# A change to a kernel

A Trainium2 kernel in Tile. Each change is traced through the code before it is run; then its result is given, and at the end why.

## The inputs

From the reference program:

~~~python
kernel_name = 'mk_decoder_preln_d1_seqx_r4_683c66'
~~~

The reference program's inputs, by name, type and shape:

~~~text
x: float32 [32, 128, 256]
ctx_1024: float32 [32, 128, 256]
L0_attn_Wq: float32 [256, 256]
L0_attn_bq: float32 [256]
L0_attn_Wk: float32 [256, 256]
L0_attn_bk: float32 [256]
L0_attn_Wv: float32 [256, 256]
L0_attn_bv: float32 [256]
L0_attn_Wo: float32 [256, 256]
L0_attn_bo: float32 [256]
L0_xattn_Wq: float32 [256, 256]
L0_xattn_Wk: float32 [256, 256]
L0_xattn_Wv: float32 [256, 256]
L0_ffn_w1_w: float32 [1024, 256]
L0_ffn_w1_s: float32 [1024]
L0_ffn_w2_w: float32 [1024, 256]
L0_ffn_w2_s: float32 [1024]
L0_ffn_h1_w: float32 [1024, 1024]
L0_ffn_h1_s: float32 [1024]
L0_ffn_h2_w: float32 [1024, 1024]
L0_ffn_h2_s: float32 [1024]
L0_ffn_w3_w: float32 [256, 1024]
L0_ffn_w3_s: float32 [256]
~~~

## The kernel

This version passes the check below.

~~~python
from contextlib import ExitStack
import concourse.bass as bass
import concourse.tile as tile
from concourse import mybir
from concourse.bass import ts
from concourse.masks import make_identity, make_upper_triangular
from concourse._compat import with_exitstack
F32 = mybir.dt.float32
I32 = mybir.dt.int32
F32R = mybir.dt.float32r
AF = mybir.ActivationFunctionType
ALU = mybir.AluOpType
AX = mybir.AxisListType
PSUM = bass.MemoryType.PSUM
P = 128
B, S, D = 32, 128, 256
H, HD = 16, 16
HID = 1024
DC = D // P
HC = HID // P
NB = 4
TB = NB * S
NBLK = B // NB
NPAIR = B // 2
SKEW = 3
G = 4
VW = 2 * HD
LN_EPS = 1e-5
ATTN_EPS = 1e-6
A_TAGS = {"xna", "xTa", "e", "r", "ka", "qa2", "at0", "at1", "fa", "oa", "oT"}
ORDERED = {getattr(mybir.EngineType, n) for n in ("PE", "Activation", "DVE", "Pool")}
NEWTON = 3
RSQRT_SEED = 1597463007.0
FFN_SLICES = (
    [(m, k, HID) for m in (0, 1) for k in range(DC)]
    + [(m, k, HID) for m in (2, 3) for k in range(HC)]
    + [(4, k, D) for k in range(HC)]
)
QK_SCALE = 0.25
@with_exitstack
def decoder_block_kernel(
    ctx: ExitStack,
    tc: tile.TileContext,
    x: bass.AP,
    ctxT: bass.AP,
    wattn: bass.AP,
    w1T: bass.AP,
    w2T: bass.AP,
    h1T: bass.AP,
    h2T: bass.AP,
    w3T: bass.AP,
    cols: bass.AP,
    rows: bass.AP,
    out: bass.AP,
):
    nc = tc.nc
    const = ctx.enter_context(tc.tile_pool(name="const", bufs=1))
    xpool = ctx.enter_context(tc.tile_pool(name="xpool", bufs=1))
    tiny = ctx.enter_context(tc.tile_pool(name="tiny", bufs=1))
    small = ctx.enter_context(tc.tile_pool(name="small", bufs=4))
    col = const.tile([P, cols.shape[1]], F32, name="col")
    flags = const.tile([P, 2 * len(FFN_SLICES)], F32, name="flags")
    ident = const.tile([P, P], F32, name="ident")
    make_identity(nc, ident)
    causal = const.tile([P, P], F32, name="causal")
    make_upper_triangular(nc, causal, val=1.0, diag=True)
    warm = tiny.tile([P, 1], F32, name="warm")
    nc.vector.memset(warm, 0.0)
    nc.scalar.activation(warm, warm, AF.Exp)
    nc.scalar.dma_start(out=col, in_=cols)
    C_PAR, C_PARS, C_BQ, C_BK, C_W1, C_W2, C_H1, C_H2 = 0, 2, 4, 6, 8, 16, 24, 32
    row = const.tile([P, 3, D], F32, name="row")
    xs = [xpool.tile([P, 2, D], F32, tag=f"x{n}", name=f"x{n}") for n in range(NPAIR)]
    def batch(b):
        return xs[b // 2][:, b % 2, :]
    W1, W2, H1 = (
        const.tile([P, w.shape[0] // P, w.shape[1]], F32R, name=n) for n, w in (("W1", w1T), ("W2", w2T), ("H1", h1T))
    )
    nc.gpsimd.memset(flags, 0.0)
    nmean3 = tiny.tile([P, B], F32, name="nmean3")
    rstd3 = tiny.tile([P, B], F32, name="rstd3")
    def load(n, dst):
        which, k, width = FFN_SLICES[n]
        nc.gpsimd.dma_start(out=dst[:, k, :], in_=(w1T, w2T, h1T, h2T, w3T)[which][ts(k, P), :])
    def again(raws, n):
        which, k, width = FFN_SLICES[n]
        pieces = []
        for h in range(0, width, TB):
            cols = slice(h, min(h + TB, width))
            raw = raws()[:, : cols.stop - h]
            nc.sync.dma_start(out=raw, in_=(w1T, w2T, h1T, h2T, w3T)[which][ts(k, P), cols])
            pieces.append((raw, cols))
        return n, pieces
    def test(dst, n, pieces):
        for raw, cols in pieces:
            flag = 2 * n + cols.start // TB
            nc.vector.scalar_tensor_tensor(
                raw, raw, 1.0, dst[:, FFN_SLICES[n][1], cols].bitcast(F32), ALU.mult, ALU.not_equal,
                accum_out=flags[:, flag : flag + 1],
            )
    def pair_stats(n, nmean, rstd):
        mv = small.tile([P, 2, 2], F32, tag="mv", name="mv")
        for j in range(2):
            st = small.tile([P, 6], F32, tag="st", name="st")
            nc.vector.bn_stats(out=st, in_=xs[n][:, j, :])
            nc.vector.bn_aggr(out=mv[:, j, :], in_=st)
        nc.vector.tensor_scalar(nmean, mv[:, :, 0], -1.0, None, ALU.mult)
        v = small.tile([P, 2], F32, tag="v", name="v")
        nc.vector.tensor_scalar(v, mv[:, :, 1], LN_EPS, None, ALU.add)
        nc.vector.tensor_scalar(rstd.bitcast(I32), v.bitcast(I32), -0.5, RSQRT_SEED, ALU.mult, ALU.add)
        hv = small.tile([P, 2], F32, tag="hv", name="hv")
        nc.vector.tensor_scalar(hv, v, -0.5, None, ALU.mult)
        t = small.tile([P, 2], F32, tag="t", name="t")
        for _ in range(NEWTON):
            nc.gpsimd.tensor_tensor(t, rstd, rstd, ALU.mult)
            nc.gpsimd.tensor_tensor(t, t, hv, ALU.mult)
            nc.gpsimd.tensor_scalar(t, t, 1.5, None, ALU.add)
            nc.gpsimd.tensor_tensor(rstd, rstd, t, ALU.mult)
    X_TAGS = [f"r{i}" for i in range(4)]
    S_TAGS = [f"r{i}" for i in range(4, 20)]
    G_TAGS = X_TAGS + ["r20"] + [f"l{i}" for i in range(11)]
    hid, psum = {}, {}
    def ffn_bank(name):
        return psum["pool"].tile([P, TB], F32, tag=psum["tag"], name=name)
    def temporary(tag, name, bufs, width=TB):
        return hid["r"].tile([P, width], F32, tag=tag, name=name, bufs=bufs)
    def split(t, name, tags, engine=nc.gpsimd):
        high, low = (
            hid[tag[0]].tile([P, TB], F32R, tag=tag, name=f"{name}{part}", bufs=1)
            for tag, part in zip(tags, "hl")
        )
        (engine.copy if engine is nc.scalar else engine.tensor_copy)(high, t)
        nc.vector.tensor_tensor(low, t, high.bitcast(F32), ALU.subtract)
        return high, low
    def ffn_input(blk, res):
        xns = []
        for j in range(NB):
            b = blk * NB + j
            xn = temporary("xn", "xn", 4, D)
            nc.vector.tensor_scalar(
                xn, batch(b), nmean3[:, b : b + 1], rstd3[:, b : b + 1], ALU.add, ALU.mult
            )
            xns.append(xn)
        pts = []
        for c in range(DC):
            pt = ffn_bank("pt")
            for j in range(NB):
                nc.tensor.transpose(pt[:, ts(j, S)], xns[j][:, ts(c, P)], ident)
            pts.append(pt)
        yield
        for c in range(DC):
            res.append(split(pts[c], "x", X_TAGS[2 * c : 2 * c + 2], nc.scalar))
    def hidden(w, src, c):
        pp = ffn_bank("ph")
        for k, parts in enumerate(src):
            for part in range(2):
                nc.tensor.matmul(
                    pp,
                    lhsT=w[:, k, ts(c, P)],
                    rhs=parts[part],
                    start=(k == 0 and part == 0),
                    stop=(k == len(src) - 1 and part == 1),
                )
        return pp
    def ffn_gate(src, c, res):
        one, two = hidden(W1, src, c), hidden(W2, src, c)
        yield
        sil = temporary("sil", "sil", 2)
        nc.scalar.activation(sil, one, AF.Silu, scale=col[:, C_W1 + c : C_W1 + c + 1])
        t = temporary("h", "hs", 3)
        nc.vector.scalar_tensor_tensor(t, two, col[:, C_W2 + c : C_W2 + c + 1], sil, ALU.mult, ALU.mult)
        res.append(split(t, "s", S_TAGS[2 * c : 2 * c + 2]))
    def ffn_gelu(w, src, c, c_scale, tags, res):
        pp = hidden(w, src, c)
        yield
        t = temporary("h", "hg", 3)
        nc.scalar.activation(t, pp, AF.Gelu, scale=col[:, c_scale + c : c_scale + c + 1])
        res.append(split(t, "g", tags[2 * c : 2 * c + 2]))
    def whole(parts):
        for _ in parts:
            pass
    late = [n for n, (which, _, _) in enumerate(FFN_SLICES) if which > 2]
    edge = ctx.enter_context(tc.tile_pool(name="edge", bufs=1, side="right"))
    edge.tile([P, 120], F32, name="edge")
    right, left, ffn = ctx.enter_context(ExitStack()), ExitStack(), ctx.enter_context(ExitStack())
    with left, tc.manual_schedule(engines=ORDERED):
        def pool(stack, name, bufs, **kw):
            return stack.enter_context(tc.tile_pool(name=name, bufs=bufs, **kw))
        wb, att_b = pool(left, "wb", 1, side="left"), pool(left, "att_b", 2, side="left")
        wa, att_a = pool(right, "wa", 1, side="right"), pool(right, "att_a", 2, side="right")
        stages = pool(right, "stages", 2, side="right")
        ps_s = pool(left, "ps_s", 1, space=PSUM)
        ps_m = pool(left, "ps_m", 4, space=PSUM)
        psum.update(pool=ps_m, tag="m")
        def buffer(shape, dtype, tag, name, **kw):
            side = att_a if tag in A_TAGS else att_b
            return side.tile(shape, dtype, tag=tag, name=name, **kw)
        WA = wa.tile([P, 4, DC, D], F32, name="WA")
        WB = wb.tile([P, 3, DC, D], F32, name="WB")
        loads = iter(range(NPAIR))
        def load_x(count):
            for _, n in zip(range(count), loads):
                nc.sync.dma_start(out=xs[n], in_=x[2 * n : 2 * n + 2].rearrange("b s d -> s b d"))
        def load_w(queue, n):
            queue.dma_start(
                out=WA[:, n] if n < 4 else WB[:, n - 4], in_=wattn[n].rearrange("(c p) o -> p c o", p=P)
            )
        cT0 = buffer([P, DC, 2 * S], F32, tag="cT", name="cT")
        load_x(1)
        load_w(nc.scalar, 6)
        nc.sync.dma_start(out=cT0, in_=ctxT[:, : 2 * S].rearrange("(c p) t -> p c t", p=P))
        load_w(nc.scalar, 5)
        load_w(nc.sync, 0)
        load_w(nc.scalar, 1)
        load_x(1)
        load_w(nc.sync, 2)
        nc.sync.dma_start(out=row, in_=rows.partition_broadcast(P))
        load_w(nc.sync, 3)
        load_x(2)
        load_w(nc.sync, 4)
        load_x(NPAIR)
        WQ, WK, WV, WO = (WA[:, n] for n in range(4))
        XQ, XK, XV = (WB[:, n] for n in range(3))
        va, vb = (
            [side.tile([P, 2, H, VW], F32, name=f"{name}{n}") for n in range(2)]
            for side, name in ((wa, "va"), (wb, "vb"))
        )
        zs = [wb.tile([P, G, 32], F32, name=f"z{n}") for n in range(2)]
        sel = tiny.tile([P, 4], F32, name="sel")
        ones = wb.tile([P, P], F32R, name="ones")
        def fill(v):
            nc.gpsimd.memset(v[:, :, :, HD:], 1.0)
        def constants():
            for z in zs:
                nc.gpsimd.memset(z, 0.0)
            nc.vector.tensor_reduce(
                sel, ident.rearrange("p (g u i) -> p i g u", g=G, i=4)[:, :, :, 0:2], AX.XY, ALU.add
            )
            nc.vector.tensor_scalar(ones, ident, 0.0, 1.0, ALU.mult, ALU.add)
        def bank(name):
            return ps_m.tile([P, 4, S], F32, tag="m", name=name)
        def scores_banks(name):
            return [ps_s.tile([P, 2, 4, S], F32, tag=f"s{u}", name=f"{name}{u}") for u in range(2)]
        def normed_pair(n, nmean, rstd, tag):
            xns = []
            for j in range(2):
                xn = buffer([P, D], F32, tag=tag, name=tag, bufs=4)
                nc.gpsimd.tensor_scalar(
                    xn, xs[n][:, j, :], nmean[:, j : j + 1], rstd[:, j : j + 1], ALU.add, ALU.mult
                )
                xns.append(xn)
            return xns
        def transposed_pair(xns, tag):
            pt = bank("pt").rearrange("p a s -> p (a s)").rearrange("p (c j s) -> p c j s", c=DC, j=2)
            for j in range(2):
                for c in range(DC):
                    nc.tensor.transpose(pt[:, c, j, :], xns[j][:, ts(c, P)], ident)
            xT = buffer([P, DC, 2 * S], F32, tag=tag, name=tag, bufs=1)
            nc.scalar.copy(xT.rearrange("p c t -> p (c t)"), pt.rearrange("p c j s -> p (c j s)"))
            return xT
        def project(w, src):
            pp = bank("pp").rearrange("p a s -> p (a s)").rearrange("p (c t) -> p c t", c=DC)
            for c in range(DC):
                for d in range(DC):
                    nc.tensor.matmul(
                        pp[:, c, :], lhsT=w[:, d, ts(c, P)], rhs=src[:, d, :], start=(d == 0), stop=(d == DC - 1)
                    )
            return pp
        def token_major(pp, w, src):
            for d in range(DC):
                nc.tensor.matmul(pp, lhsT=src[:, d, :], rhs=w[:, d, :], start=(d == 0), stop=(d == DC - 1))
            return pp
        def values(w, src):
            pp = bank("pv").rearrange("p a s -> p (a s)").rearrange("p (j o) -> p j o", j=2)
            for j in range(2):
                token_major(pp[:, j, :], w, src[:, :, ts(j, S)])
            return pp.rearrange("p j (h e) -> p j h e", e=HD)
        def masked(src, c0, tag):
            two = buffer([P, DC, 2, 2 * S], F32, tag=tag, name=tag)
            for par in range(2):
                nc.gpsimd.tensor_scalar(
                    two[:, :, par, :], src, col[:, c0 + par : c0 + par + 1], 0.0, ALU.mult, ALU.add
                )
            return two
        def scores(sc, loaded, streamed, j, c, start, stop):
            for g in range(G):
                nc.tensor.matmul(
                    sc[g // 2][:, g % 2, 2 * c : 2 * c + 2, :],
                    lhsT=loaded[32 * g : 32 * g + 32, c, ts(j, S)],
                    rhs=streamed[32 * g : 32 * g + 32, c, :, ts(j, S)],
                    start=start,
                    stop=stop,
                )
        def weighted(weights, v, tag):
            pf = bank("pf")
            for i in range(4):
                for g in range(G):
                    nc.tensor.matmul(
                        pf[32 * g : 32 * g + 32, i, :],
                        lhsT=v[:, 4 * i + g, :],
                        rhs=weights[g // 2][:, g % 2, i, :],
                        start=True,
                        stop=True,
                    )
            f = buffer([P, 4, S], F32, tag=tag, name=tag)
            nc.scalar.copy(f, pf)
            return f
        def divided(f, add, tag):
            po = bank("po")
            for i in range(4):
                nc.tensor.transpose(po[:, i, :], f[:, i, :], ident)
            po = po.rearrange("p i (g w) -> p (i g) w", w=VW)
            rden = small.tile([P, H], F32, tag="rden", name="rden", bufs=2)
            if add:
                nc.vector.tensor_scalar(rden, po[:, :, HD], add, None, ALU.add)
                nc.vector.reciprocal(rden, rden)
            else:
                nc.vector.reciprocal(rden, po[:, :, HD])
            o = buffer([P, D], F32, tag=tag, name=tag)
            nc.vector.tensor_tensor(
                o.rearrange("p (h e) -> p h e", e=HD),
                po[:, :, 0:HD],
                rden.unsqueeze(2).to_broadcast([P, H, HD]),
                ALU.mult,
            )
            return o
        def pair_scalars():
            return (
                small.tile([P, 2], F32, tag="nmean", name="nmean"),
                small.tile([P, 2], F32, tag="rstd", name="rstd"),
            )
        A = [dict() for _ in range(NPAIR)]
        def a_norm(m):
            scal = pair_scalars()
            pair_stats(m, *scal)
            A[m]["xn"] = normed_pair(m, *scal, "xna")
        def a_bias(m):
            for j in range(2):
                nc.gpsimd.tensor_tensor(xs[m][:, j, :], xs[m][:, j, :], row[:, 1, :], ALU.add)
        def a_transpose(m):
            A[m]["xT"] = transposed_pair(A[m].pop("xn"), "xTa")
        def phi(pp, c0, tag=None):
            e = buffer([P, DC, 2 * S], F32, tag="e", name="e", bufs=1)
            r = buffer([P, DC, 2 * S], F32, tag="r", name="r", bufs=1)
            for c in range(DC):
                nc.scalar.activation(e[:, c, :], pp[:, c, :], AF.Exp, bias=col[:, c0 + c : c0 + c + 1])
            for c in range(DC):
                nc.scalar.activation(r[:, c, :], pp[:, c, :], AF.Relu, bias=col[:, c0 + c : c0 + c + 1])
            t = buffer([P, DC, 2 * S], F32, tag=tag, name=tag) if tag else e
            nc.vector.scalar_tensor_tensor(t, e, 1.0, r, ALU.min, ALU.add)
            return t
        def a_keys(m):
            A[m]["k"] = phi(project(WK, A[m]["xT"]), C_BK, "ka")
        def a_queries(m):
            A[m]["q"] = masked(phi(project(WQ, A[m]["xT"]), C_BQ), C_PAR, "qa2")
        def a_values(m):
            A[m]["v"] = v = va[m % 2]
            nc.vector.tensor_tensor(
                v[:, :, :, 0:HD],
                values(WV, A[m].pop("xT")),
                row[:, 0, :].rearrange("p (h e) -> p h e", e=HD).unsqueeze(1).to_broadcast([P, 2, H, HD]),
                ALU.add,
            )
        def a_scores(m, j):
            sc = scores_banks("sa")
            for c in range(DC):
                scores(sc, A[m]["k"], A[m]["q"], j, c, True, True)
            A[m]["w", j] = weights = []
            for u in range(2):
                at = buffer([P, 2, 4, S], F32, tag=f"at{u}", name="at", bufs=1)
                nc.vector.tensor_tensor(
                    at.rearrange("p g i s -> p (g i) s"),
                    sc[u].rearrange("p g i s -> p (g i) s"),
                    causal.unsqueeze(1).to_broadcast([P, 8, S]),
                    ALU.mult,
                )
                weights.append(at)
        def a_weighted(m, j):
            A[m]["f", j] = weighted(A[m].pop(("w", j)), A[m]["v"][:, j], "fa")
        def a_divide(m, j):
            A[m]["o", j] = divided(A[m].pop(("f", j)), ATTN_EPS, "oa")
        def a_turn(m, j):
            pt = bank("pot").rearrange("p a s -> p (a s)")[:, : DC * S]
            o = A[m].pop(("o", j))
            for c in range(DC):
                nc.tensor.transpose(pt[:, ts(c, P)], o[:, ts(c, P)], ident)
            oT = buffer([P, DC, S], F32, tag="oT", name="oT")
            nc.scalar.copy(oT.rearrange("p c s -> p (c s)"), pt)
            A[m]["oT", j] = oT
        def a_out(m, j):
            pp = token_major(bank("pw").rearrange("p a s -> p (a s)")[:, :D], WO, A[m].pop(("oT", j)))
            nc.vector.tensor_tensor(xs[m][:, j, :], pp, xs[m][:, j, :], ALU.add)
            if j == 1:
                scal = pair_scalars()
                pair_stats(m, *scal)
                Bs[m]["xn"] = normed_pair(m, *scal, "xnb")
        Bs = [dict() for _ in range(NPAIR)]
        def b_load(m):
            cT = buffer([P, DC, 2 * S], F32, tag="cT", name="cT")
            nc.sync.dma_start(out=cT, in_=ctxT[:, ts(m, 2 * S)].rearrange("(c p) t -> p c t", p=P))
            Bs[m]["c"] = cT
        def b_transpose(m):
            Bs[m]["xT"] = transposed_pair(Bs[m].pop("xn"), "xTb")
        def b_queries(m):
            pp = project(XQ, Bs[m].pop("xT"))
            Bs[m]["q"] = q = buffer([P, DC, 2 * S], F32, tag="qb", name="qb")
            nc.scalar.copy(q, pp)
            Bs[m]["q2"] = masked(q, C_PARS, "qb2")
        def b_keys(m):
            pp = project(XK, Bs[m].pop("c"))
            Bs[m]["k"] = k = buffer([P, DC, 2 * S], F32, tag="kb", name="kb")
            nc.scalar.copy(k, pp)
            Bs[m]["k2"] = k2 = buffer([P, DC, 2, 2 * S], F32, tag="kb2", name="kb2", bufs=1)
            for par in range(2):
                nc.scalar.activation(
                    k2[:, :, par, :], pp, AF.Copy, scale=col[:, C_PARS + par : C_PARS + par + 1]
                )
        def b_values(m):
            Bs[m]["v"] = v = vb[m % 2]
            nc.scalar.copy(v[:, :, :, 0:HD], values(XV, Bs[m]["c"]))
        def b_maxima(m, j):
            sc = scores_banks("sm")
            for c in range(DC):
                scores(sc, Bs[m]["q"], Bs[m]["k2"], j, c, True, True)
            z = zs[j]
            nm = small.tile([P, G, 4], F32, tag="nm", name="nm", bufs=2)
            for u in range(2):
                nc.vector.tensor_reduce(
                    nm[:, 2 * u : 2 * u + 2, :], sc[u], AX.X, ALU.max, negate=True
                )
            high = z[:, :, 0:4].bitcast(F32R)
            nc.vector.tensor_copy(high, nm)
            nc.vector.tensor_tensor(z[:, :, 4:8], nm, z[:, :, 0:4], ALU.subtract)
        def b_turn_maxima(m, j):
            pz = bank("pz").rearrange("p a s -> p (a s)")[:, :S]
            nc.tensor.transpose(pz, zs[j].rearrange("p g r -> p (g r)"), ident)
            mT = buffer([P, 4, S], F32R, tag="mT", name="mT")
            nc.vector.tensor_tensor(
                mT, pz.unsqueeze(1).to_broadcast([P, 4, S]), sel.unsqueeze(2).to_broadcast([P, 4, S]), ALU.mult
            )
            Bs[m]["mT", j] = mT
        def b_scores(m, j):
            sc = scores_banks("se")
            for c in range(DC):
                scores(sc, Bs[m]["k"], Bs[m]["q2"], j, c, c == 0, False)
            mT = Bs[m].pop(("mT", j))
            for g in range(G):
                nc.tensor.matmul(
                    sc[g // 2][:, g % 2],
                    lhsT=ones[32 * g : 32 * g + 32, :],
                    rhs=mT[32 * g : 32 * g + 32],
                    start=False,
                    stop=True,
                )
            Bs[m]["w", j] = weights = []
            for u in range(2):
                pr = buffer([P, 2, 4, S], F32, tag=f"pr{u}", name="pr", bufs=1)
                nc.scalar.activation(pr, sc[u], AF.Exp)
                weights.append(pr)
        def b_weighted(m, j):
            Bs[m]["f", j] = weighted(Bs[m].pop(("w", j)), Bs[m]["v"][:, j], "fb")
        def b_divide(m, j):
            o = divided(Bs[m].pop(("f", j)), None, "ob")
            nc.gpsimd.tensor_tensor(xs[m][:, j, :], xs[m][:, j, :], o, ALU.add)
            if j == 1:
                pair_stats(m, nmean3[:, 2 * m : 2 * m + 2], rstd3[:, 2 * m : 2 * m + 2])
        both = [
            (b_maxima, 0, 0), (b_weighted, -1, 1), (a_divide, -1, 1), (b_transpose, 1), (b_values, 1),
            (a_scores, 0, 0), (b_turn_maxima, 0, 0), (b_divide, -1, 1), (a_turn, -1, 1), (a_transpose, 1),
            (b_queries, 1), (b_scores, 0, 0), (a_weighted, 0, 0), (a_out, -1, 1), (a_keys, 1),
            (b_maxima, 0, 1), (b_weighted, 0, 0), (a_divide, 0, 0), (a_bias, 1), (a_queries, 1),
            (a_scores, 0, 1), (b_turn_maxima, 0, 1), (b_divide, 0, 0), (a_turn, 0, 0), (b_keys, 1),
            (b_scores, 0, 1), (a_weighted, 0, 1), (a_out, 0, 0), (a_norm, 2), (a_values, 1), (b_load, 2),
        ]
        first = [
            (a_norm, 2), (a_scores, 0, 0), (a_turn, -1, 1), (a_queries, 1), (a_out, -1, 1),
            (a_weighted, 0, 0), (a_scores, 0, 1), (a_divide, 0, 0), (a_keys, 1), (a_values, 1),
            (a_weighted, 0, 1), (a_turn, 0, 0), (a_bias, 2), (a_transpose, 2), (a_out, 0, 0), (a_divide, 0, 1),
            (b_transpose, 1), (b_queries, 1), (b_load, 2),
        ]
        prologue = SKEW
        def beside():
            if fills:
                begun.append(fills.pop(0)())
                next(begun[-1])
        def settle():
            while begun:
                whole(begun.pop(0))
        alone = [
            (b_load, 2), (b_maxima, 0, 0), settle, (b_weighted, -1, 1), (a_divide, -1, 1), (b_transpose, 1),
            (b_values, 1), (b_turn_maxima, 0, 0), (b_divide, -1, 1), (a_turn, -1, 1),
            (b_queries, 1), (b_scores, 0, 0), (a_out, -1, 1), beside,
            (b_maxima, 0, 1), settle, (b_weighted, 0, 0), beside,
            (b_turn_maxima, 0, 1), (b_divide, 0, 0), settle, (b_keys, 1), (b_scores, 0, 1), beside,
        ]
        last = [
            (b_maxima, 0, 0), settle, (b_weighted, -1, 1), beside, (b_turn_maxima, 0, 0), (b_divide, -1, 1),
            settle, (b_scores, 0, 0), beside, (b_maxima, 0, 1), settle, (b_weighted, 0, 0), beside,
            (b_turn_maxima, 0, 1), (b_divide, 0, 0), settle, (b_scores, 0, 1), beside,
        ]
        rest = [(b_weighted, -1, 1), settle, beside, (b_divide, -1, 1), settle]
        def step(m):
            b = m - SKEW
            units = (
                first if m < prologue else both if m < NPAIR
                else alone if b < NPAIR - 1 else last if b < NPAIR else rest
            )
            for unit in units:
                if unit in (beside, settle):
                    if (a_out, NPAIR - 1, 1) in done:
                        unit()
                    continue
                f, ahead, *j = unit
                n = ahead + (b if f.__name__.startswith("b_") else m)
                if 0 <= n < NPAIR and (f, n, *j) not in done:
                    done.add((f, n, *j))
                    f(n, *j)
                    if (f, n, *j) == (a_out, NPAIR - 1, 1):
                        right.close()
                        hid["r"] = pool(ffn, "hr", 1, side="right", reuse_waits="tile")
        block, begun = {"x": [], "s": [], "g": []}, []
        fills = [lambda: ffn_input(0, block["x"])]
        fills += [lambda c=c: ffn_gate(block["x"], c, block["s"]) for c in range(HC)]
        fills += [lambda c=c: ffn_gelu(H1, block["s"], c, C_H1, G_TAGS, block["g"]) for c in range(2)]
        done = {(a_norm, 0), (a_norm, 1), (a_bias, 0), (a_bias, 1), (a_transpose, 1)}
        done |= {(b_load, 0), (b_keys, 0), (b_values, 0)}
        Bs[0]["c"] = cT0
        a_norm(0)
        b_values(0)
        b_keys(0)
        a_transpose(0)
        a_queries(0)
        a_norm(1)
        a_keys(0)
        fill(va[0])
        a_values(0)
        a_transpose(1)
        a_bias(0)
        a_bias(1)
        for v in (va[1], vb[0], vb[1]):
            fill(v)
        constants()
        spare = [n for n, (which, _, _) in enumerate(FFN_SLICES) if which <= 2]
        for m in range(NPAIR + SKEW + 1):
            waiting = None
            if m >= prologue and spare:
                n = spare.pop(0)
                dst = (W1, W2, H1)[FFN_SLICES[n][0]]
                load(n, dst)
                waiting = again(lambda: stages.tile([P, TB], F32, tag="stage", name="stage"), n)
            step(m)
            if waiting:
                test(dst, *waiting)
    with ffn:
        wf = pool(ffn, "wf", 1, side="left", reuse_waits="tile")
        H2 = wf.tile([P, HC, HID], F32R, name="H2")
        W3 = wf.tile([P, HC, D], F32R, name="W3")
        for n in late:
            load(n, (H2, W3)[FFN_SLICES[n][0] - 3])
        hid["l"] = pool(ffn, "hl", 1, side="left", reuse_waits="tile")
        psum.update(pool=pool(ffn, "ps_f", 8, space=PSUM, reuse_waits="tile"), tag="mm")
        late = iter(late)
        for blk in range(NBLK):
            if blk:
                for _, n in zip(range(4), late):
                    test((H2, W3)[FFN_SLICES[n][0] - 3], *again(lambda: temporary("sil", "raw", 2), n))
                block = {"x": [], "s": [], "g": []}
                whole(ffn_input(blk, block["x"]))
            for c in range(len(block["s"]), HC):
                whole(ffn_gate(block["x"], c, block["s"]))
            for c in range(len(block["g"]), HC):
                whole(ffn_gelu(H1, block["s"], c, C_H1, G_TAGS, block["g"]))
            h = []
            for c in range(HC):
                whole(ffn_gelu(H2, block["g"], c, C_H2, S_TAGS, h))
            if blk == NBLK - 1:
                nc.vector.tensor_reduce(warm, flags, AX.X, ALU.add)
                one = tiny.tile([P, 1], F32, name="one")
                nc.gpsimd.memset(one, 1.0)
                pc = ffn_bank("pc")
                nc.tensor.matmul(pc[0:1, 0:1], lhsT=warm, rhs=one, start=True, stop=True)
                inexact = tiny.tile([1, 1], mybir.dt.int32, name="inexact")
                nc.vector.tensor_scalar(inexact, pc[0:1, 0:1], 0.0, None, ALU.is_gt)
            for j in range(NB):
                b = blk * NB + j
                py = ffn_bank("py")
                for k in range(HC):
                    for part in range(2):
                        nc.tensor.matmul(
                            py[:, :D],
                            lhsT=h[k][part][:, ts(j, S)],
                            rhs=W3[:, k, :],
                            start=(k == 0 and part == 0),
                            stop=(k == HC - 1 and part == 1),
                        )
                y = temporary("y", "y", 2, D)
                nc.vector.tensor_tensor(y, py[:, :D], row[:, 2, :], ALU.mult)
                nc.gpsimd.tensor_tensor(y, y, batch(b), ALU.add)
                nc.sync.dma_start(out=out[b], in_=y)
    n_inexact = nc.values_load(
        inexact[0:1, 0:1], min_val=0, max_val=1, skip_runtime_bounds_check_because="it is 0 or 1"
    )
    with tc.If(n_inexact > 0):
        with tc.tile_pool(name="wg", bufs=1) as wg, tc.tile_pool(name="hig", bufs=2) as hig, tc.tile_pool(
            name="ps_g", bufs=8, space=PSUM
        ) as ps_g:
            full = []
            for w in (w1T, w2T, h1T, h2T, w3T):
                t = wg.tile([P, w.shape[0] // P, w.shape[1]], F32, name=f"G{len(full)}")
                nc.sync.dma_start(out=t, in_=w.rearrange("(c p) o -> p c o", p=P))
                full.append(t)
            def product(w, src, c):
                pp = ps_g.tile([P, TB], F32, tag="mm", name="pg")
                for k, t in enumerate(src):
                    nc.tensor.matmul(
                        pp[:, :S], lhsT=w[:, k, ts(c, P)], rhs=t, start=(k == 0), stop=(k == len(src) - 1)
                    )
                return pp[:, :S]
            def layer(make):
                res = []
                for c in range(HC):
                    t = hig.tile([P, S], F32, tag="gh", name="gh", bufs=20)
                    make(t, c)
                    res.append(t)
                return res
            for b in range(B):
                xn = hig.tile([P, D], F32, tag="xn", name="gxn")
                nc.vector.tensor_scalar(
                    xn, batch(b), nmean3[:, b : b + 1], rstd3[:, b : b + 1], ALU.add, ALU.mult
                )
                h = []
                for c in range(DC):
                    pt = ps_g.tile([P, TB], F32, tag="mm", name="gpt")
                    nc.tensor.transpose(pt[:, :S], xn[:, ts(c, P)], ident)
                    t = hig.tile([P, S], F32, tag="xT", name="gxT", bufs=4)
                    nc.scalar.copy(t, pt[:, :S])
                    h.append(t)
                def gated(t, c):
                    sil = hig.tile([P, S], F32, tag="gs", name="gs")
                    nc.scalar.activation(
                        sil, product(full[0], h, c), AF.Silu, scale=col[:, C_W1 + c : C_W1 + c + 1]
                    )
                    nc.vector.scalar_tensor_tensor(
                        t, product(full[1], h, c), col[:, C_W2 + c : C_W2 + c + 1], sil, ALU.mult, ALU.mult
                    )
                h = layer(gated)
                for w, c_scale in ((full[2], C_H1), (full[3], C_H2)):
                    h = layer(
                        lambda t, c: nc.scalar.activation(
                            t, product(w, h, c), AF.Gelu, scale=col[:, c_scale + c : c_scale + c + 1]
                        )
                    )
                py = ps_g.tile([P, TB], F32, tag="mm", name="pgy")
                for k in range(HC):
                    nc.tensor.matmul(
                        py[:, :D], lhsT=h[k], rhs=full[4][:, k, :], start=(k == 0), stop=(k == HC - 1)
                    )
                y = hig.tile([P, D], F32, tag="gy", name="gy")
                nc.vector.tensor_tensor(y, py[:, :D], row[:, 2, :], ALU.mult)
                nc.gpsimd.tensor_tensor(y, y, batch(b), ALU.add)
                nc.sync.dma_start(out=out[b], in_=y)
def kernel(**inputs):
    import numpy as np
    import concourse.bacc as bacc
    from concourse.bass_utils import run_bass_kernel_spmd as run
    a = {k: np.asarray(v) for k, v in inputs.items()}
    def columns(v):
        return v.reshape(-1, P).T
    odd = (np.arange(P) // HD) % 2
    parity = np.stack([1 - odd, odd], axis=1).astype(np.float32)
    scaled_parity = np.where(parity > 0, np.float32(QK_SCALE), np.float32(0))
    by_group = np.arange(D).reshape(DC, 2, G, HD).transpose(0, 2, 1, 3).reshape(D)
    arrays = {
        "x": a["x"],
        "ctxT": a["ctx_1024"].reshape(B * S, D).T,
        "wattn": np.stack(
            [
                (a[n][by_group] if n[-2:] in ("Wq", "Wk") else a[n]).T
                for n in (
                    "L0_attn_Wq", "L0_attn_Wk", "L0_attn_Wv", "L0_attn_Wo",
                    "L0_xattn_Wq", "L0_xattn_Wk", "L0_xattn_Wv",
                )
            ]
        ),
        "w1T": a["L0_ffn_w1_w"].T,
        "w2T": a["L0_ffn_w2_w"].T,
        "h1T": a["L0_ffn_h1_w"].T,
        "h2T": a["L0_ffn_h2_w"].T,
        "w3T": a["L0_ffn_w3_w"].T,
        "cols": np.concatenate(
            [parity, scaled_parity]
            + [
                columns(a[n][by_group] if n[-2:] in ("bq", "bk") else a[n])
                for n in (
                    "L0_attn_bq", "L0_attn_bk",
                    "L0_ffn_w1_s", "L0_ffn_w2_s", "L0_ffn_h1_s", "L0_ffn_h2_s",
                )
            ],
            axis=1,
        ),
        "rows": np.stack([a["L0_attn_bv"], a["L0_attn_bo"], a["L0_ffn_w3_s"]]),
    }
    nc = bacc.Bacc("TRN2", target_bir_lowering=False, num_devices=1)
    ins, args = {}, []
    for name, v in arrays.items():
        v = np.ascontiguousarray(v)
        ins[f"in_{name}_dram"] = v
        args.append(
            nc.dram_tensor(f"in_{name}_dram", v.shape, mybir.dt.from_np(v.dtype), kind="ExternalInput").ap()
        )
    args.append(nc.dram_tensor("out_0_dram", (B, S, D), F32, kind="ExternalOutput").ap())
    with tile.TileContext(nc) as tc:
        decoder_block_kernel(tc, *args)
    r = run(nc, [ins], core_ids=[0])
    return r.results[0]["out_0_dram"]
~~~

## The check

Each version is built for the chip and then run in the instruction-level simulator with its race detector on. The run must end, and the outputs must be finite and agree with the reference within bounds. A version can fail by a data race, a semaphore race, a deadlock, NaN or inf, wrong values, a read of memory that it has not written, or a refusal by the build. The simulator fills memory that was never written with NaN and refuses most reads of bytes that still belong to an earlier tile. Tile gives a tile its slot at its first write; tiles of one tag take their slots in the order in which the code first writes them, while other ready work may be reordered; a deadlock over slots is found when the kernel is built.

## Change 1, to the kernel above

~~~diff
--- before.py
+++ after.py
@@ -64,9 +64,12 @@
     make_identity(nc, ident)
     causal = const.tile([P, P], F32, name="causal")
     make_upper_triangular(nc, causal, val=1.0, diag=True)
-    warm = tiny.tile([P, 1], F32, name="warm")
-    nc.vector.memset(warm, 0.0)
-    nc.scalar.activation(warm, warm, AF.Exp)
+    warms = tiny.tile([P, 2], F32, name="warms")
+    zero, warm = warms[:, 0:1], warms[:, 1:2]
+    nc.vector.memset(zero, 0.0)
+    def load_exp():
+        nc.scalar.activation(warm, zero, AF.Exp)
+    load_exp()
     nc.scalar.dma_start(out=col, in_=cols)
     C_PAR, C_PARS, C_BQ, C_BK, C_W1, C_W2, C_H1, C_H2 = 0, 2, 4, 6, 8, 16, 24, 32
     row = const.tile([P, 3, D], F32, name="row")
@@ -98,7 +101,7 @@
                 raw, raw, 1.0, dst[:, FFN_SLICES[n][1], cols].bitcast(F32), ALU.mult, ALU.not_equal,
                 accum_out=flags[:, flag : flag + 1],
             )
-    def pair_stats(n, nmean, rstd):
+    def pair_stats(n, nmean, rstd, engine=nc.gpsimd):
         mv = small.tile([P, 2, 2], F32, tag="mv", name="mv")
         for j in range(2):
             st = small.tile([P, 6], F32, tag="st", name="st")
@@ -112,10 +115,10 @@
         nc.vector.tensor_scalar(hv, v, -0.5, None, ALU.mult)
         t = small.tile([P, 2], F32, tag="t", name="t")
         for _ in range(NEWTON):
-            nc.gpsimd.tensor_tensor(t, rstd, rstd, ALU.mult)
-            nc.gpsimd.tensor_tensor(t, t, hv, ALU.mult)
-            nc.gpsimd.tensor_scalar(t, t, 1.5, None, ALU.add)
-            nc.gpsimd.tensor_tensor(rstd, rstd, t, ALU.mult)
+            engine.tensor_tensor(t, rstd, rstd, ALU.mult)
+            engine.tensor_tensor(t, t, hv, ALU.mult)
+            engine.tensor_scalar(t, t, 1.5, None, ALU.add)
+            engine.tensor_tensor(rstd, rstd, t, ALU.mult)
     X_TAGS = [f"r{i}" for i in range(4)]
     S_TAGS = [f"r{i}" for i in range(4, 20)]
     G_TAGS = X_TAGS + ["r20"] + [f"l{i}" for i in range(11)]
@@ -124,71 +127,80 @@
         return psum["pool"].tile([P, TB], F32, tag=psum["tag"], name=name)
     def temporary(tag, name, bufs, width=TB):
         return hid["r"].tile([P, width], F32, tag=tag, name=name, bufs=bufs)
-    def split(t, name, tags, engine=nc.gpsimd):
-        high, low = (
-            hid[tag[0]].tile([P, TB], F32R, tag=tag, name=f"{name}{part}", bufs=1)
-            for tag, part in zip(tags, "hl")
-        )
-        (engine.copy if engine is nc.scalar else engine.tensor_copy)(high, t)
-        nc.vector.tensor_tensor(low, t, high.bitcast(F32), ALU.subtract)
+    def part(name, tag):
+        return hid[tag[0]].tile([P, TB], F32R, tag=tag, name=name, bufs=1)
+    lows = []
+    def split(t, name, tags, high_engine=nc.gpsimd, low_engine=nc.vector):
+        high, low = part(f"{name}h", tags[0]), part(f"{name}l", tags[1])
+        (high_engine.copy if high_engine is nc.scalar else high_engine.tensor_copy)(high, t)
+        lows.append(lambda: low_engine.tensor_tensor(low, t, high.bitcast(F32), ALU.subtract))
         return high, low
-    def ffn_input(blk, res):
+    def finish():
+        while lows:
+            lows.pop(0)()
+    def ffn_norm(blk, engine=nc.vector):
         xns = []
-        for j in range(NB):
-            b = blk * NB + j
-            xn = temporary("xn", "xn", 4, D)
-            nc.vector.tensor_scalar(
-                xn, batch(b), nmean3[:, b : b + 1], rstd3[:, b : b + 1], ALU.add, ALU.mult
-            )
+        for n in range(2 * blk, 2 * blk + 2):
+            xn = stages.tile([P, 2, D], F32, tag="stage", name="xn")
+            for j in range(2):
+                b = 2 * n + j
+                engine.tensor_scalar(
+                    xn[:, j, :], batch(b), nmean3[:, b : b + 1], rstd3[:, b : b + 1], ALU.add, ALU.mult
+                )
             xns.append(xn)
+        return xns
+    def ffn_input(xns, res):
         pts = []
         for c in range(DC):
             pt = ffn_bank("pt")
             for j in range(NB):
-                nc.tensor.transpose(pt[:, ts(j, S)], xns[j][:, ts(c, P)], ident)
+                nc.tensor.transpose(pt[:, ts(j, S)], xns[j // 2][:, j % 2, ts(c, P)], ident)
             pts.append(pt)
         yield
         for c in range(DC):
             res.append(split(pts[c], "x", X_TAGS[2 * c : 2 * c + 2], nc.scalar))
+        finish()
     def hidden(w, src, c):
         pp = ffn_bank("ph")
         for k, parts in enumerate(src):
-            for part in range(2):
+            for p in range(2):
                 nc.tensor.matmul(
                     pp,
                     lhsT=w[:, k, ts(c, P)],
-                    rhs=parts[part],
-                    start=(k == 0 and part == 0),
-                    stop=(k == len(src) - 1 and part == 1),
+                    rhs=parts[p],
+                    start=(k == 0 and p == 0),
+                    stop=(k == len(src) - 1 and p == 1),
                 )
         return pp
-    def ffn_gate(src, c, res):
+    def ffn_gate(src, c, res, low_engine=nc.vector):
         one, two = hidden(W1, src, c), hidden(W2, src, c)
         yield
         sil = temporary("sil", "sil", 2)
         nc.scalar.activation(sil, one, AF.Silu, scale=col[:, C_W1 + c : C_W1 + c + 1])
         t = temporary("h", "hs", 3)
         nc.vector.scalar_tensor_tensor(t, two, col[:, C_W2 + c : C_W2 + c + 1], sil, ALU.mult, ALU.mult)
-        res.append(split(t, "s", S_TAGS[2 * c : 2 * c + 2]))
-    def ffn_gelu(w, src, c, c_scale, tags, res):
+        finish()
+        res.append(split(t, "s", S_TAGS[2 * c : 2 * c + 2], low_engine=low_engine))
+    def ffn_gelu(w, src, c, c_scale, tags, res, low_engine=nc.vector):
         pp = hidden(w, src, c)
         yield
         t = temporary("h", "hg", 3)
         nc.scalar.activation(t, pp, AF.Gelu, scale=col[:, c_scale + c : c_scale + c + 1])
-        res.append(split(t, "g", tags[2 * c : 2 * c + 2]))
+        res.append(split(t, "g", tags[2 * c : 2 * c + 2], low_engine=low_engine))
+        finish()
     def whole(parts):
         for _ in parts:
             pass
     late = [n for n, (which, _, _) in enumerate(FFN_SLICES) if which > 2]
     edge = ctx.enter_context(tc.tile_pool(name="edge", bufs=1, side="right"))
     edge.tile([P, 120], F32, name="edge")
-    right, left, ffn = ctx.enter_context(ExitStack()), ExitStack(), ctx.enter_context(ExitStack())
-    with left, tc.manual_schedule(engines=ORDERED):
-        def pool(stack, name, bufs, **kw):
-            return stack.enter_context(tc.tile_pool(name=name, bufs=bufs, **kw))
+    ffn, right, left = (ctx.enter_context(ExitStack()) for _ in range(3))
+    def pool(stack, name, bufs, **kw):
+        return stack.enter_context(tc.tile_pool(name=name, bufs=bufs, **kw))
+    stages = pool(ffn, "stages", 2, side="right")
+    with tc.manual_schedule(engines=ORDERED):
         wb, att_b = pool(left, "wb", 1, side="left"), pool(left, "att_b", 2, side="left")
         wa, att_a = pool(right, "wa", 1, side="right"), pool(right, "att_a", 2, side="right")
-        stages = pool(right, "stages", 2, side="right")
         ps_s = pool(left, "ps_s", 1, space=PSUM)
         ps_m = pool(left, "ps_m", 4, space=PSUM)
         psum.update(pool=ps_m, tag="m")
@@ -207,9 +219,9 @@
             )
         cT0 = buffer([P, DC, 2 * S], F32, tag="cT", name="cT")
         load_x(1)
+        load_w(nc.scalar, 5)
+        nc.sync.dma_start(out=cT0, in_=ctxT[:, : 2 * S].rearrange("(c p) t -> p c t", p=P))
         load_w(nc.scalar, 6)
-        nc.sync.dma_start(out=cT0, in_=ctxT[:, : 2 * S].rearrange("(c p) t -> p c t", p=P))
-        load_w(nc.scalar, 5)
         load_w(nc.sync, 0)
         load_w(nc.scalar, 1)
         load_x(1)
@@ -332,7 +344,7 @@
         A = [dict() for _ in range(NPAIR)]
         def a_norm(m):
             scal = pair_scalars()
-            pair_stats(m, *scal)
+            pair_stats(m, *scal, engine=nc.gpsimd if m else nc.vector)
             A[m]["xn"] = normed_pair(m, *scal, "xna")
         def a_bias(m):
             for j in range(2):
@@ -407,7 +419,7 @@
             nc.scalar.copy(q, pp)
             Bs[m]["q2"] = masked(q, C_PARS, "qb2")
         def b_keys(m):
-            pp = project(XK, Bs[m].pop("c"))
+            pp = project(XK, Bs[m]["c"])
             Bs[m]["k"] = k = buffer([P, DC, 2 * S], F32, tag="kb", name="kb")
             nc.scalar.copy(k, pp)
             Bs[m]["k2"] = k2 = buffer([P, DC, 2, 2 * S], F32, tag="kb2", name="kb2", bufs=1)
@@ -484,8 +496,12 @@
                 begun.append(fills.pop(0)())
                 next(begun[-1])
         def settle():
-            while begun:
-                whole(begun.pop(0))
+            for parts in begun:
+                whole(parts)
+            finish()
+            if block["s"] and begun:
+                load_exp()
+            begun.clear()
         alone = [
             (b_load, 2), (b_maxima, 0, 0), settle, (b_weighted, -1, 1), (a_divide, -1, 1), (b_transpose, 1),
             (b_values, 1), (b_turn_maxima, 0, 0), (b_divide, -1, 1), (a_turn, -1, 1),
@@ -519,18 +535,18 @@
                         right.close()
                         hid["r"] = pool(ffn, "hr", 1, side="right", reuse_waits="tile")
         block, begun = {"x": [], "s": [], "g": []}, []
-        fills = [lambda: ffn_input(0, block["x"])]
-        fills += [lambda c=c: ffn_gate(block["x"], c, block["s"]) for c in range(HC)]
-        fills += [lambda c=c: ffn_gelu(H1, block["s"], c, C_H1, G_TAGS, block["g"]) for c in range(2)]
+        fills = [lambda: ffn_input(block["xn"], block["x"])]
+        fills += [lambda c=c: ffn_gate(block["x"], c, block["s"], nc.gpsimd) for c in range(HC)]
+        fills += [lambda c=c: ffn_gelu(H1, block["s"], c, C_H1, G_TAGS, block["g"], nc.gpsimd) for c in range(2)]
         done = {(a_norm, 0), (a_norm, 1), (a_bias, 0), (a_bias, 1), (a_transpose, 1)}
         done |= {(b_load, 0), (b_keys, 0), (b_values, 0)}
         Bs[0]["c"] = cT0
         a_norm(0)
+        b_keys(0)
         b_values(0)
-        b_keys(0)
         a_transpose(0)
+        a_norm(1)
         a_queries(0)
-        a_norm(1)
         a_keys(0)
         fill(va[0])
         a_values(0)
@@ -551,29 +567,68 @@
             step(m)
             if waiting:
                 test(dst, *waiting)
-    with ffn:
+            if m == NPAIR - 1:
+                block["xn"] = ffn_norm(0, nc.gpsimd)
+        left.close()
         wf = pool(ffn, "wf", 1, side="left", reuse_waits="tile")
         H2 = wf.tile([P, HC, HID], F32R, name="H2")
         W3 = wf.tile([P, HC, D], F32R, name="W3")
-        for n in late:
-            load(n, (H2, W3)[FFN_SLICES[n][0] - 3])
         hid["l"] = pool(ffn, "hl", 1, side="left", reuse_waits="tile")
         psum.update(pool=pool(ffn, "ps_f", 8, space=PSUM, reuse_waits="tile"), tag="mm")
-        late = iter(late)
+        def last_weights(n):
+            return (H2, W3)[FFN_SLICES[n][0] - 3]
+        loading, testing = iter(late), iter(late)
+        def load_some():
+            for _, n in zip(range(3), loading):
+                load(n, last_weights(n))
+        def raw():
+            return temporary("sil", "raw", 2)
+        def layer(blk, w, src, c_scale, tags, res):
+            waiting = None
+            for c in range(len(res), HC):
+                load_some()
+                parts = ffn_gelu(w, src, c, c_scale, tags, res)
+                if blk and c % 4 == 0:
+                    n = next(testing, None)
+                    waiting = None if n is None else (last_weights(n), *again(raw, n))
+                whole(parts)
+                if waiting and c % 4 == 3:
+                    test(*waiting)
+        def project_out(py, h, j, chunks):
+            for k in chunks:
+                for p in range(2):
+                    nc.tensor.matmul(
+                        py[:, :D],
+                        lhsT=h[k][p][:, ts(j, S)],
+                        rhs=W3[:, k, :],
+                        start=(k == 0 and p == 0),
+                        stop=(k == HC - 1 and p == 1),
+                    )
+        def put_out(py, b):
+            y = temporary("y", "y", 2, D)
+            nc.vector.tensor_tensor(y, py[:, :D], row[:, 2, :], ALU.mult)
+            (nc.vector if b == B - 1 else nc.gpsimd).tensor_tensor(y, y, batch(b), ALU.add)
+            nc.sync.dma_start(out=out[b], in_=y)
         for blk in range(NBLK):
-            if blk:
-                for _, n in zip(range(4), late):
-                    test((H2, W3)[FFN_SLICES[n][0] - 3], *again(lambda: temporary("sil", "raw", 2), n))
-                block = {"x": [], "s": [], "g": []}
-                whole(ffn_input(blk, block["x"]))
             for c in range(len(block["s"]), HC):
                 whole(ffn_gate(block["x"], c, block["s"]))
-            for c in range(len(block["g"]), HC):
-                whole(ffn_gelu(H1, block["s"], c, C_H1, G_TAGS, block["g"]))
-            h = []
-            for c in range(HC):
-                whole(ffn_gelu(H2, block["g"], c, C_H2, S_TAGS, h))
-            if blk == NBLK - 1:
+            finish()
+            layer(blk, H1, block["s"], C_H1, G_TAGS, block["g"])
+            h, xns, begun = [], None, []
+            if blk < NBLK - 1:
+                xns = ffn_norm(blk + 1)
+            layer(blk, H2, block["g"], C_H2, S_TAGS, h)
+            block = {"x": [], "s": [], "g": []}
+            pys = [ffn_bank("py") for _ in range(2)]
+            for j in range(2):
+                project_out(pys[j], h, j, range(HC - 1))
+            for j in range(2):
+                project_out(pys[j], h, j, [HC - 1])
+                put_out(pys[j], blk * NB + j)
+            if xns:
+                begun = ffn_input(xns, block["x"])
+                next(begun)
+            else:
                 nc.vector.tensor_reduce(warm, flags, AX.X, ALU.add)
                 one = tiny.tile([P, 1], F32, name="one")
                 nc.gpsimd.memset(one, 1.0)
@@ -581,22 +636,13 @@
                 nc.tensor.matmul(pc[0:1, 0:1], lhsT=warm, rhs=one, start=True, stop=True)
                 inexact = tiny.tile([1, 1], mybir.dt.int32, name="inexact")
                 nc.vector.tensor_scalar(inexact, pc[0:1, 0:1], 0.0, None, ALU.is_gt)
-            for j in range(NB):
-                b = blk * NB + j
+            for j in range(2, NB):
                 py = ffn_bank("py")
-                for k in range(HC):
-                    for part in range(2):
-                        nc.tensor.matmul(
-                            py[:, :D],
-                            lhsT=h[k][part][:, ts(j, S)],
-                            rhs=W3[:, k, :],
-                            start=(k == 0 and part == 0),
-                            stop=(k == HC - 1 and part == 1),
-                        )
-                y = temporary("y", "y", 2, D)
-                nc.vector.tensor_tensor(y, py[:, :D], row[:, 2, :], ALU.mult)
-                nc.gpsimd.tensor_tensor(y, y, batch(b), ALU.add)
-                nc.sync.dma_start(out=out[b], in_=y)
+                project_out(py, h, j, range(HC))
+                whole(begun)
+                put_out(py, blk * NB + j)
+    for stack in (left, right, ffn):
+        stack.close()
     n_inexact = nc.values_load(
         inexact[0:1, 0:1], min_val=0, max_val=1, skip_runtime_bounds_check_because="it is 0 or 1"
     )
~~~

### Trace

1. The hunks, in order.
- `warm` becomes column 1 of `warms` [P, 2]. Column 0 is `zero`, and `load_exp()` may run repeatedly.
- `pair_stats` takes an engine for its Newton steps.
- `split` queues its low half in `lows`, and `finish()` issues it.
- `ffn_norm` writes two [P, 2, D] tiles of tag `stage`. `ffn_input` reads them, and the `xn` tag of `hr` disappears.
- Gates and gelus take a low engine. `stages` moves to the `ffn` stack, below `wa`.
- The `wattn` slice 5 and 6 loads swap, `b_keys` no longer pops `"c"`, and `settle` calls `finish` and perhaps `load_exp`.
- Startup calls are reordered, and `ffn_norm(0, nc.gpsimd)` runs after step 15.
- The whole feed-forward part now lies inside `manual_schedule`, with loads spread by `load_some`, tests spread by `layer`, and outputs split into `project_out` and `put_out`.

2. `warms`: is either column read before a write? `nc.vector.memset(zero, 0.0)` precedes `nc.scalar.activation(warm, zero, AF.Exp)`. The later reader of `warm` is the `pc` matmul, after `tensor_reduce(warm, flags, ...)`. The `load_exp` calls all come from `settle`, which runs only in `step`, before that reduce. Tile orders the write pair, so this closes.

3. `pair_stats` for m = 0 on DVE: `t`, `rstd` and `hv` are [P, 2] SBUF tiles, and `tensor_tensor` and `tensor_scalar` are legal there. Later calls pass no engine, or `nc.gpsimd`, as before. Every operand is in SBUF, so Pool's lack of a PSUM port is not touched.

4. Does every low half get written before a matmul reads it?
- `ffn_input` calls `finish()` after both splits, so x is complete.
- A gate calls `finish()` before its own split, so low c−1 is issued in gate c and low 7 remains.
- In the main loop a bare `finish()` follows the gates. In the overlapped part `settle` ends with `finish()`.
- `ffn_gelu` calls `finish()` after its append.
So `layer(H1)` starts with all sixteen s parts issued, and `layer(H2)` and `project_out` likewise.

5. Does delaying the low half overrun tag `h`, bufs=3? In gate c, `t_c` is written while `t_{c-1}` still awaits its low. `t_{c-3}`, the tile whose slot is taken, had its low issued in gate c−2. A strict program order per engine is therefore no cycle. On Pool the new low reads `t` and `high`, both SBUF tiles; only the x split reads PSUM, and there the engines are ACT and DVE.

6. Fills: do they run out exactly? There are 1 + 8 + 2 = 11. `beside` is enabled once `(a_out, 15, 1)` is done, in step 16. Step 16 gives 3, step 17 gives 3, step 18 (`last`) gives 4, and step 19 (`rest`) gives 1: 11. Each `beside` has a `settle` before the next one, the end of step 16 being settled after `b_maxima` in step 17. So at most two `m` banks of four are held, and only `ps_s` work or self-contained bank users come between.

7. Tag `stage`, two slots of 2 KiB: who holds them? `spare` has 2 + 2 + 8 = 12 entries, used at m = 3 to 14. At the end of m = 14 `test` reads the last raws. `ffn_norm(0)` runs after step 15, when `spare` is empty. Batches 0 to 3 are pairs 0 and 1, whose `b_divide` wrote `nmean3` and `rstd3` long before (b is already 12). The transposes in step 16 read `block["xn"]`. Later `ffn_norm(blk + 1)` takes the slots between the two layers, after the transposes of the current block have been issued. Shapes [P, 512] and [P, 2, 256] have equal bytes.

8. Pool nesting: the right side now holds `edge`, `stages`, `wa`, `att_a`. `right.close()` removes the last two, and `hr` opens above `stages`. Is it larger? `hr` lost four `xn` tiles of 1 KiB, 4 KiB, and `stages` keeps 2 × 2 KiB, so the sum is unchanged. `left.close()` comes before `wf`, `hl` and `ps_f`, after the last `settle`; the PSUM pools `ps_s` (4 banks) and `ps_m` (4) are gone before the eight of `ps_f`. Closing order within `ffn` is the reverse of opening.

9. Do the bufs=1 tags survive program order? x uses r0–r3, read by gates; g[0] and g[1] reuse r0–r3, written only after all eight gates. The next x is written in `whole(begun)` at j = 2, after every H2 `hidden` has read g. s and h share r4–r19: h is written after all of H1 has read s, and the next s comes after all the `project_out` calls. G_TAGS counts 4 + 1 + 11 = 16. No writer is ahead of an older reader.

10. Weights: are H2 and W3 loaded before use? In block 0, `len(block["g"])` is 2, so `layer(H1)` makes six trips of three loads, 18 ≥ 16. `zip(range(3), loading)` stops on the range first, so no slice is lost. All 16 loads are traced before the first H2 matmul, and Tile orders that read after them. They go out on Pool and wait for bytes whose earlier users are already issued.

11. Tests: for blk ≥ 1, each layer fetches at c = 0 and 4 and tests at c = 3 and 7. Four slices per block finish 16 in blocks 1 to 4. `waiting = (last_weights(n), *again(raw, n))` has three items, matching `test(dst, n, pieces)`. An H2 slice uses both `sil` slots; the gates' sils were read earlier, and no sil is written until the next block. With `next(testing, None)` exhausted, `waiting` is None. The flags reduce in block 7 follows all tests.

12. `mm` banks, eight: in the written order the longest hold is two `pt` and one `py`, three. The split groups `range(HC - 1)` then `[7]` for two `py` are in separate banks. Does the second group's start disturb the first? The Trainium skill on PSUM says a first-matmul clear reaches only the bank of its output, so the interleaving is harmless. Stop comes only at k = 7, p = 1; `put_out` follows it.

13. `b_keys(0)` before `b_values(0)`: `"c"` is kept, so both orders find it. `a_norm(1)` before `a_queries(0)` takes two of four `xna` slots, and its x1 load depends on no Pool work.

14. Names: the later `def layer(make)` rebinds `layer` only after the block loop. `block` and `begun` are rebound after the last `settle`. The add in `put_out` on DVE for the last batch has SBUF inputs only. `whole([])` in block 7 does nothing.

15. Nothing traced fails. The riskiest new access is the deferred low half read by `layer(blk, H1, ...)`, closed by the bare `finish()` before it. The remaining doubt is strict engine order over slots in the feed-forward part, where steps 5, 7, 9, 11 and 12 found no cycle. The forecast is a pass.

Verdict before the run: it passes the check (chance of passing: 83 in 100).

### Result

The version passed the check. It also gave the right result on a Trainium2 chip.

## Why change 1 passed

A near version deadlocked:

~~~text
DeadlockException: Deadlock detected!
Tile stage_5374 (needed by I-5375, InstDMACopy from kernel.py::94) is waiting for a slot of tag 'stage' (without tag= or offset=, a tile's tag is its name) of pool 'stages' (bufs=2); all of that tag's slots are held by xn_5357, xn_5360.
Tile cT_6081 (needed by I-6082, InstDMACopy from kernel.py::412) is waiting for a slot of tag 'cT' (without tag= or offset=, a tile's tag is its name) of pool 'att_b' (bufs=2); all of that tag's slots are held by cT_5748, cT_6079.
Tile sa0_5809 (needed by I-5811, InstMatmult from kernel.py::299) is waiting for a slot of tag 's0' of pool 'ps_s' (bufs=1); all of that tag's slots are held by sm0_5752.
[cut]
~~~

From that version to this one:

~~~diff
--- before.py
+++ after.py
@@ -532,6 +532,4 @@
                     done.add((f, n, *j))
                     f(n, *j)
-                    if (f, n, *j) == (a_norm, NPAIR - 1):
-                        block["xn"] = ffn_norm(0, nc.gpsimd)
                     if (f, n, *j) == (a_out, NPAIR - 1, 1):
                         right.close()
@@ -570,4 +568,6 @@
             if waiting:
                 test(dst, *waiting)
+            if m == NPAIR - 1:
+                block["xn"] = ffn_norm(0, nc.gpsimd)
         left.close()
         wf = pool(ffn, "wf", 1, side="left", reuse_waits="tile")
~~~

The tag `stage` has `bufs=2`, shared by the raw slices of `again` and the two `xn` tiles of `ffn_norm(0, nc.gpsimd)`. `xn` is released only when `ffn_input` transposes it, in the `beside` calls that open once `(a_out, NPAIR - 1, 1)` is done, in step 16. `spare` has 2 + 2 + 8 = 12 slices, used at m = 3 to 14. This version writes `xn` under `if m == NPAIR - 1:`, after `step(15)`, when the last `test` has already been issued at the end of m = 14.

The near version called `ffn_norm` when `(a_norm, NPAIR - 1)` ran, which `(a_norm, 2)` does in step 13. The slice of m = 14 still had to come. The message says so: `stage_5374`, needed by the DMA in `again`, waits while `xn_5357` and `xn_5360` hold both slots. The `test` for that slice sits in DVE's fixed program order (`ORDERED`) before step 15's work, and the transposes come later still, so the wait closes on itself. The `cT` and `s0` lines are likely consequences: `sm0_5752` would be read by a DVE reduction behind the stalled `test`.

The rule comes from the message, and from the code's fixed order: a slot must be released by work that does not stand behind its waiter. The build found this, so no program was produced.

The trace in hindsight. Step 7 decided it: it counted 12 `spare` entries, m = 3 to 14, and put `ffn_norm(0)` after step 15, the placement whose earlier form deadlocked. Step 15 named the deferred low half as riskiest, although the near version failed on `stage`.

Step 2 is false: "The `load_exp` calls all come from `settle`". One bare `load_exp()` follows its definition at startup; it writes `warm` after `memset(zero, 0.0)`, so the conclusion stands. The recounts of the other steps agree: 11 fills, 18 loads offered for 16 slices, four slices tested per block over blocks 1 to 4.

The result settles step 15's doubt about slot cycles under fixed engine order for this build; the right chip result was given separately.

To carry over. When a long-lived tile joins a tag with few slots under a fixed engine order, list every later user of that tag and check that the work releasing the tile does not stand behind one that is still waiting for a slot.
